# A change to a kernel

A Trainium2 kernel in raw Bass. Each change is traced through the code before it is run; then its result is given, and at the end why.

## The inputs

From the reference program:

~~~python
kernel_name = 'mk_adaln_d1_jaxref_r8_7af9f9'
~~~

The reference program's inputs, by name, type and shape:

~~~text
L0_attn_x: float32 [8, 512, 128]
L0_attn_ln_g: float32 [128]
L0_attn_ln_b: float32 [128]
L0_attn_W_qkv: float32 [128, 384]
L0_attn_b_qkv: float32 [384]
L0_attn_W_gate: float32 [128, 128]
L0_attn_b_gate: float32 [128]
L0_attn_W_proj: float32 [128, 128]
L0_attn_b_proj: float32 [128]
L0_ffn_w12: float32 [8, 512, 128]
L0_ffn_w3: float32 [8, 128, 256]
L0_ffn_gate_w: float32 [8, 128]
L0_c: float32 [8, 128]
L0_wmod: float32 [128, 768]
~~~

## The kernel

This version passes the check below. Parts that the changes do not touch are left out, as marked.

~~~python
import concourse.bass as bass
from concourse import mybir
from contextlib import ExitStack
import math
def adaln_block(nc, x, ln_g, ln_b, w_qkv, b_qkv, w_gate, b_gate, w_proj, b_proj, w12, w3, gate_w, c, wmod, out):
    fp32 = mybir.dt.float32
    f32r = mybir.dt.float32r
    ALU = mybir.AluOpType
    ACT = mybir.ActivationFunctionType
    AX = mybir.AxisListType
    B, T, D = x.shape
    NT = T // 128
    HEADS, DH = 16, D // 16
    E, H2, _ = w12.shape
    H = H2 // 2
    KH = H // 128
    EPS = 1e-5
    LN_EXP_SET = 6
    G_, LB_, BQ_, BK_, BV_, BG_, BP_, C_, GW_ = 0, 1, 2, 3, 4, 5, 6, 7, 7 + B
    NROWS = 7 + B + E
    SA, CA, GA, SB, CB, GB = range(6)
    M = E * KH
    DIFF = 11
    LINKS = 18
    FRONT_D = [[0], [1], [2, 3], [4], [5, 6], [7, 8], [9], [10, 11], [12], [13], [14], [15], [], [], [], []]
    LAG_J = 4
    LAG = 3
    RING = 4
    prob_dram = nc.dram_tensor("prob_scratch", (B, E, T), fp32).ap()
    ctx = ExitStack()
    with ctx:
        def sb(name, shape, dt=fp32):
            return ctx.enter_context(nc.sbuf_tensor(name, shape, dt))
        def sem(name):
            return ctx.enter_context(nc.semaphore(name))
        def two(name, shape, dt=fp32):
            return [sb(f"{name}{n}", shape, dt) for n in range(2)]
# ... lines 38 to 53 left out
        wqkv_g = sb("wqkv_g", [128, 3 * D])
        wgate_sb = sb("wgate_sb", [128, D])
        wproj_sb = sb("wproj_sb", [128, D])
        bias_qkv = sb("bias_qkv", [128, 3])
# ... lines 58 to 76 left out
        xn = two("xn", [128, NT, D])
        hT = two("hT", [128, T])
        sq = sb("sq", [128, T])
        expz = sb("expz", [128, T])
# ... lines 81 to 103 left out
        NW = 4
# ... lines 105 to 134 left out
        bank = [ctx.enter_context(nc.psum_tensor(f"bank{n}", [128, 512], fp32)) for n in range(8)]
        names = """x_first x_rest small_in wqkv_in wgate_in wproj_in wmod_in
            ident0 ident_ready consts selects cols_p cols_ready siluc modp setup_v biasp projp projj wsetup
            stats1_done meanvar1_done vareps1_done rstd1_done xn_done xnT_done hT_done hc_p z_p hc_done sg_done expz_done softplus_done shift_done
            sq_done var_p lnvar_done rstd2_done gm_p lngm_done invgm_done xh_done gate_done k_p v_p q_p
            tk_done uk_done k_done tq_done uq_done q_done vhi_done vlo_done ksum_done qk_done den_p lnden_done
            invden_done qn_done vrep_p kv_done kvsum_done qkvj_done y_p yT_done x2T_p x2_done
            cstats_done cmeanvar_done cvareps_done crstd_done cxn_done cxnT_done h2T_done h2hi_done h2lo_done
# ... lines 143 to 147 left out
        PRIMED = {"x2T_p", "x2_done", "outT_done", "outT_p",
                  "res_done"}
        def prime(eng, *names):
            for name in names:
                eng.sem_inc(s[name], 1)
        def wait(eng, name, count):
            if isinstance(count, int) and count <= 0:
                return
            eng.wait_ge(s[name], count + 1 if name in PRIMED else count)
        def pipelined(eng, step, lead=True):
            if lead:
                step(-1, 1, False, True, False)
            step(0, 0, True, True, False)
            with eng.Fori(1, B - 2, 2) as b:
                step(b, 1, True, True, True)
                step(b + 1, 0, True, True, True)
            step(B - 1, 1, True, False, True)
            step(B, 0, False, False, True)
        def lagged(b, p, i, lag, has_back, has_old, M=M):
            if i >= lag:
                return [(b, p, i - lag)] if has_back else []
            return [(b - 1, 1 - p, M + i - lag)] if has_old else []
        def lagged_j(b, p, j, lag, has_back, has_old):
            return lagged(b, p, j, lag, has_back, has_old, DH)
        def batch(buf, b):
            return buf[:, bass.ds(b * T, T)]
        def tiles(buf, b):
            return buf[:, bass.ds(b * NT, NT), :]
        def column(buf2d, b):
            return buf2d[:, bass.ds(b, 1)]
        @block.sync
        def _(sp):
# ... lines 180 to 184 left out
            sp.wait_ge(s["small_in"], 16 * 7)
            sp.dma_start(wgate_sb[:, :], w_gate).then_inc(s["wgate_in"], 16)
            sp.dma_start(wqkv_sb[:, :], w_qkv).then_inc(s["wqkv_in"], 16)
            sp.dma_start(x_all[:, 2 * NT:, :], x_t[:, 2 * NT:, :]).then_inc(s["x_rest"], 16)
            def load_expert(e, q):
                wait(sp, "w12T_p", e - 1)
                wait(sp, "w3T_p", e - 1)
                sp.dma_start(w12_nat[q][:, :, :], w12[bass.ds(e, 1)].rearrange("e (a p) d -> p (e a) d", p=128))\
                    .then_inc(s[f"w12_in{q}"], 16)
                sp.dma_start(w3_nat[q][:, :], w3[bass.ds(e, 1)].rearrange("e d h -> d (e h)"))\
                    .then_inc(s[f"w3_in{q}"], 16)
# ... lines 196 to 200 left out
            def spread(f):
                wait(sp, "probT_done", f + 1)
                sp.dma_start(prob_dram[bass.ds(f, 1)].rearrange("b e t -> (b e) t"), probT[:, :])\
                    .then_inc(s["prob_out"], 16)
                sp.wait_ge(s["prob_out"], 16 * (f + 1))
                sp.sem_inc(s["prob_passed"], 1)
                for e in range(E):
                    wait(sp, "pup_done", f * M + (e + 1 - RING) * KH)
                    sp.dma_start(batch(prob_row, e % RING),
                                 prob_dram[bass.ds(f, 1), e, :].to_broadcast([128, T])).then_inc(s[f"p_in{e % RING}"], 16)
            def store(b, p):
                wait(sp, "res_done", b + 1)
                sp.dma_start(out_t[:, bass.ds(b * NT, NT), :], out_sb[p]).then_inc(s["stored"], 16)
# ... lines 214 to 224 left out
        def _(pool):
# ... lines 226 to 247 left out
            def rstd_of(prefix, f, p):
                wait(pool, f"{prefix}meanvar_done", f + 1)
                wait(pool, f"{prefix}xn_done", f - 1)
                pool.tensor_tensor(vareps[p][:, :], meanvar[p][:, :, 1], eps_tiles[:, 0:NT], ALU.add)\
                    .then_inc(s[f"{prefix}vareps_done"], 1)
                wait(pool, f"{prefix}vareps_done", f + 1)
                pool.tensor_tensor(rstd[p][:, :], vareps[p][:, :], minus_half[:, 0:NT], ALU.pow)\
                    .then_inc(s[f"{prefix}rstd_done"], 1)
            pool.wait_ge(s["consts"], 4)
            def first_rstd_of(tokens, n):
                pool.wait_ge(s["meanvar1_done"], n)
                pool.tensor_tensor(first_vareps[:, tokens], first_meanvar[:, tokens, 1], eps_tiles[:, tokens], ALU.add)\
                    .then_inc(s["vareps1_done"], 1)
                pool.wait_ge(s["vareps1_done"], n)
                pool.tensor_tensor(first_rstd[:, tokens], first_vareps[:, tokens], minus_half[:, tokens], ALU.pow)\
                    .then_inc(s["rstd1_done"], 1)
            first_rstd_of(slice(0, 2 * NT), 1)
            def front_d(f, fp, i):
                if i == 1:
                    rstd_of("c", f, fp)
                if i == 11:
                    wait(pool, "route", f * LINKS + (DIFF + 1))
                    pool.tensor_tensor(ratio[:, :], euler[:, :], diff[:, :], ALU.pow).then_inc(s["ratio_done"], 1)
            def step_b(b, p, has_back, has_front, has_old):
                f, fp = b + 1, 1 - p
                for j in range(DH):
                    if j == 2 and has_back:
                        wait(pool, "ksum_done", b + 1)
                        wait(pool, "q_done", b + 1)
                        wait(pool, "den_p", b)
                        pool.tensor_tensor(qk[:, :], ksum[:, :], qT[p][:, :], ALU.mult).then_inc(s["qk_done"], 1)
                    if j == 4 and has_back:
                        wait(pool, "invden_done", b + 1)
                        pool.tensor_tensor(qn[p][:, :], qT[p][:, :], inv_den[:, :], ALU.mult)\
                            .then_inc(s["qn_done"], 1)
                    if j == 4 and has_front:
                        wait(pool, "rstd2_done", f + 1)
                        wait(pool, "q_p", f)
                        pool.tensor_tensor(xh[:, :], hc[:, :], rstd2[:, :], ALU.mult).then_inc(s["xh_done"], 1)
                    for pb, pp, pj in lagged_j(b, p, j, LAG_J, has_back, has_old):
                        wait(pool, "kvsum_done", pb * DH + (pj + 1))
                        wait(pool, "y_p", pb * DH + (pj + 1 - NW))
                        wait(pool, "qn_done", pb + 1)
                        pool.tensor_tensor(qkv_j[pj % NW][:, :], kvsum[pj % 2][:, :], qn[pp][:, :], ALU.mult)\
                            .then_inc(s["qkvj_done"], 1)
                    if j == 4 and has_front:
                        wait(pool, "invgm_done", f + 1)
                        wait(pool, "tq_done", f)
                        pool.tensor_tensor(gate[:, :], sg[:, :], inv_gm[:, :], ALU.mult).then_inc(s["gate_done"], 1)
                        if isinstance(f, int) and f == 0:
                            first_rstd_of(slice(2 * NT, B * NT), 2)
                    if not has_front:
                        for i in FRONT_D[j if has_back else DH + j]:
                            front_d(0, 0, i)
            pipelined(pool, step_b)
            def step_d(b, p, has_back, has_front, has_old):
                f, fp = b + 1, 1 - p
                for i in range(M):
                    for pb, pp, pi in lagged(b, p, i, LAG, has_back, has_old):
                        wait(pool, "silu_done", pb * M + (pi + 1))
                        wait(pool, "pup_done", pb * M + (pi + 1))
                        pool.tensor_tensor(act_h[pi % RING][:, :], act_h[pi % RING][:, :], pup[pi % 2][:, :], ALU.mult)\
                            .then_inc(s["hid_done"], 1)
                    if has_front:
                        front_d(f, fp, i)
            pipelined(pool, step_d, lead=False)
        @block.scalar
        def _(act):
            prime(act, "outT_done")
            act.dma_start(rows[G_:G_ + 1, :], ln_g.rearrange("(a d) -> a d", a=1)).then_inc(s["small_in"], 16)
            act.dma_start(rows[LB_:LB_ + 1, :], ln_b.rearrange("(a d) -> a d", a=1)).then_inc(s["small_in"], 16)
            act.dma_start(rows[BQ_:BQ_ + 3, :], b_qkv.rearrange("(a d) -> a d", a=3)).then_inc(s["small_in"], 16)
            act.dma_start(rows[BG_:BG_ + 1, :], b_gate.rearrange("(a d) -> a d", a=1)).then_inc(s["small_in"], 16)
            act.dma_start(rows[BP_:BP_ + 1, :], b_proj.rearrange("(a d) -> a d", a=1)).then_inc(s["small_in"], 16)
            act.dma_start(rows[C_:C_ + B, :], c).then_inc(s["small_in"], 16)
            act.dma_start(rows[GW_:GW_ + E, :], gate_w).then_inc(s["small_in"], 16)
            act.wait_ge(s["cols_ready"], 1)
            act.activation(silu_c[:, :], cols[:, C_:C_ + B], ACT.Silu).then_inc(s["siluc"], 1)
            act.wait_ge(s["projp"], 1)
            act.activation(proj_j[:, 0:DH // 2, :], bank[5][:, :].rearrange("p (b d) -> p b d", d=D), ACT.Copy)
            act.activation(proj_j[:, DH // 2:DH, :], bank[6][:, :].rearrange("p (b d) -> p b d", d=D), ACT.Copy)\
                .then_inc(s["projj"], 1)
            def prepare(e):
                wait(act, "w12T_p", e + 1)
                act.activation(w12_hi[:, bass.ds(e * H2, H2)], bank[3][:, :], ACT.Copy).then_inc(s["w12hi_done"], 1)
                wait(act, "w3T_p", e + 1)
                act.activation(w3_hi[:, bass.ds(e * H, H)], bank[4][:, 0:H], ACT.Copy)\
                    .then_inc(s["w3hi_done"], 1)
            def front_d(f, fp, i, to):
                if i == 5:
                    wait(act, "cxnT_done", f + 1)
                    wait(act, "h2lo_done", f - 1)
                    wait(act, "score_p", f - 1)
                    act.activation(hT[fp][:, :], to[:, :], ACT.Identity, bias=column(mod[:, SB, :], f),
                                   scale=column(mod[:, CB, :], f)).then_inc(s["h2T_done"], 1)
                if i == 8:
                    wait(act, "h2T_done", f + 1)
                    wait(act, "up_p", (f - 1) * M)
                    act.activation(h2_hi[fp][:, :], hT[fp][:, :], ACT.Copy).then_inc(s["h2hi_done"], 1)
                if i == 15:
                    wait(act, "probT_p", f + 1)
                    wait(act, "prob_out", 16 * f)
                    act.activation(probT[:, :], to[0:E, :], ACT.Copy).then_inc(s["probT_done"], 1)
            def step_b(b, p, has_back, has_front, has_old):
                f, fp = b + 1, 1 - p
                if has_front:
                    act.wait_ge(s["shift_done"], 1 if isinstance(f, int) and f < 2 else 2)
                    wait(act, "xnT_done", f - 1)
                    for t in range(NT):
                        last = act.activation(xn[fp][:, t, :], x_all[:, bass.ds(f * NT + t, 1), :], ACT.Identity,
                                              bias=column(first_shift, f * NT + t), scale=column(first_rstd, f * NT + t))
                    last.then_inc(s["xn_done"], 1)
                    act.wait_ge(s["wsetup"], 7)
                    wait(act, "xnT_done", f + 1)
                    wait(act, "z_p", f - 1)
                    act.activation(hT[fp][:, :], bank[0][:, :], ACT.Identity, bias=column(mod[:, SA, :], f),
                                   scale=column(mod[:, CA, :], f)).then_inc(s["hT_done"], 1)
                if has_front:
                    wait(act, "hc_p", f + 1)
                    wait(act, "xh_done", f)
                    act.activation(hc[:, :], bank[1][:, :], ACT.Copy).then_inc(s["hc_done"], 1)
                    wait(act, "var_p", f)
                    act.activation(sq[:, :], bank[1][:, :], ACT.Square).then_inc(s["sq_done"], 1)
                    if isinstance(f, int) and f == 0:
                        act.add_instruction(mybir.InstLoadActFuncSet(
                            name=nc.get_next_instruction_name(), act_func_set_id=LN_EXP_SET,
                            engine=mybir.EngineType.Activation))
                        act.wait_ge(s["setup_v"], 1)
                    wait(act, "z_p", f + 1)
                    act.activation(expz[:, :], bank[2][:, :], ACT.Exp, bias=minus_bg[:, :], scale=-1.0)\
                        .then_inc(s["expz_done"], 1)
                    wait(act, "expz_done", f + 1)
                    act.activation(expz[:, :], expz[:, :], ACT.Ln, bias=1.0).then_inc(s["softplus_done"], 1)
                if has_back:
                    wait(act, "den_p", b + 1)
                    act.activation(ln_den[:, :], bank[3][:, :], ACT.Ln, bias=eps_col[:, :]).then_inc(s["lnden_done"], 1)
                    wait(act, "lnden_done", b + 1)
                    wait(act, "qn_done", b)
                    act.activation(inv_den[:, :], ln_den[:, :], ACT.Exp, scale=-1.0).then_inc(s["invden_done"], 1)
                if has_front:
                    wait(act, "var_p", f + 1)
                    act.activation(ln_var[:, :], bank[1][:, :], ACT.Ln, bias=eps_col[:, :]).then_inc(s["lnvar_done"], 1)
                    wait(act, "softplus_done", f + 1)
                    wait(act, "gate_done", f)
                    act.activation(sg[:, :], expz[:, :], ACT.Exp, scale=-1.0).then_inc(s["sg_done"], 1)
                    wait(act, "lnvar_done", f + 1)
                    act.activation(rstd2[:, :], ln_var[:, :], ACT.Exp, scale=-0.5).then_inc(s["rstd2_done"], 1)
                if has_back:
                    prepare(b)
                if has_front:
                    wait(act, "gm_p", f + 1)
                    act.activation(ln_gm[:, :], bank[0][:, :], ACT.Ln, bias=eps_col[:, :]).then_inc(s["lngm_done"], 1)
                    wait(act, "lngm_done", f + 1)
                    act.activation(inv_gm[:, :], ln_gm[:, :], ACT.Exp, scale=-1.0).then_inc(s["invgm_done"], 1)
                if not has_front:
                    for i in range(6) if has_back else [M - 1]:
                        front_d(0, 0, i, bank[0])
                if has_old:
                    wait(act, "y_p", b * DH)
                    wait(act, "x2T_p", b - 1)
                    act.activation(yT[:, :], bank[7][:, :], ACT.Identity, bias=column(ga_bp, b - 1),
                                   scale=column(ga, b - 1)).then_inc(s["yT_done"], 1)
                if has_front:
                    wait(act, "v_p", f + 1)
                    wait(act, "vrep_p", f * DH - DH)
                    act.activation(v_hi[fp][:, :], bank[4][:, :], ACT.Identity, bias=bias_qkv[:, 2:3])\
                        .then_inc(s["vhi_done"], 1)
                if has_back and not has_front:
                    for i in range(6, M - 1):
                        front_d(0, 0, i, bank[0])
            pipelined(act, step_b)
            act.wait_ge(s["uk_done"], B)
            act.wait_ge(s["kv_done"], B * DH)
            act.wait_ge(s["vrep_p"], B * DH)
            def step_d(b, p, has_back, has_front, has_old):
                f, fp = b + 1, 1 - p
                for i in range(M):
                    for pb, pp, pi in lagged(b, p, i, LAG, has_back, has_old):
                        wait(act, "up_p", pb * M + (pi + 1))
                        wait(act, "hidlo_done", pb * M + (pi + 1 - RING))
                        act.activation(act_h[pi % RING][:, :], bank[pi % 2 * 2][:, :], ACT.Silu)\
                            .then_inc(s["silu_done"], 1)
                    for pb, pp, pi in lagged(b, p, i, LAG + 2, has_back, has_old):
                        wait(act, "hid_done", pb * M + (pi + 1))
                        wait(act, "down_p", pb * M + (pi + 1 - RING))
                        act.activation(hid_hi[pi % RING][:, :], act_h[pi % RING][:, :], ACT.Copy)\
                            .then_inc(s["hidhi_done"], 1)
                    if i == LAG + 4 and has_old:
                        wait(act, "down_p", b * M)
                        wait(act, "outT_p", b - 1)
                        act.activation(yT[:, :], bank[4 + (1 - p)][:, :], ACT.Copy, scale=column(gb, b - 1))\
                            .then_inc(s["outT_done"], 1)
                    if has_front:
                        front_d(f, fp, i, bank[6])
            pipelined(act, step_d, lead=False)
        @block.vector
        def _(dve):
            prime(dve, "x2_done", "res_done")
            def statistics(tokens):
                for t in tokens:
                    last = dve.bn_stats(first_stats[:, t, :], x_all[:, t, :])
                last.then_inc(s["stats1_done"], 1)
                dve.wait_ge(s["stats1_done"], 1 if tokens[0] == 0 else 2)
                for t in tokens:
                    last = dve.bn_aggr(first_meanvar[:, t, :], first_stats[:, t, :])
                last.then_inc(s["meanvar1_done"], 1)
            def shift(tokens, n):
                dve.wait_ge(s["rstd1_done"], n)
                dve.scalar_tensor_tensor(first_shift[:, tokens], first_meanvar[:, tokens, 0], -1.0,
                                         first_rstd[:, tokens], ALU.mult, ALU.mult).then_inc(s["shift_done"], 1)
            dve.wait_ge(s["x_first"], 16)
            statistics(range(0, 2 * NT))
            shift(slice(0, 2 * NT), 1)
            dve.memset(eps_col[:, :], EPS).then_inc(s["wsetup"], 1)
            dve.wait_ge(s["cols_p"], 1)
            dve.tensor_copy(cols[:, :], bank[0][:, 0:NROWS]).then_inc(s["cols_ready"], 1)
            dve.wait_ge(s["ident_ready"], 1)
            dve.tensor_scalar(centre[:, :], ident[:, :], -1.0 / D, 1.0, ALU.add, ALU.mult).then_inc(s["wsetup"], 1)
            dve.wait_ge(s["selects"], 4)
            dve.tensor_copy(sel_r[:, :, :], sel[:, :, :]).then_inc(s["wsetup"], 1)
            dve.tensor_copy(iota_e[:, :], iota_i[:, :]).then_inc(s["wsetup"], 1)
            dve.wait_ge(s["modp"], 1)
            dve.tensor_copy(mod[:, :, :], bank[1][:, 0:6 * B].rearrange("p (c b) -> p c b", b=B)).then_inc(s["wsetup"], 1)
            dve.wait_ge(s["wsetup"], 5)
            for ch in (CA, CB):
                dve.tensor_scalar(mod[:, ch, :], mod[:, ch, :], 1.0, None, ALU.add).then_inc(s["wsetup"], 1)
            dve.tensor_scalar(minus_bg[:, :], cols[:, BG_:BG_ + 1], -1.0, None, ALU.mult).then_inc(s["wsetup"], 1)
            g_raw = mod[:, GA:GB + 1:GB - GA, :]
            dve.tensor_scalar(g_sign[:, :, :], g_raw, 0.0, 2.0, ALU.is_ge, ALU.mult).then_inc(s["wsetup"], 1)
            dve.wait_ge(s["wsetup"], 9)
            dve.scalar_tensor_tensor(g_abs[:, :, :], g_sign[:, :, :], -1.0, g_raw, ALU.add, ALU.mult)\
                .then_inc(s["wsetup"], 1)
            dve.wait_ge(s["wsetup"], 10)
            dve.tensor_scalar(g_abs[:, :, :], g_abs[:, :, :], 0.25, None, ALU.max).then_inc(s["wsetup"], 1)
            dve.wait_ge(s["wsetup"], 11)
            dve.scalar_tensor_tensor(g_ab[:, :, :], g_sign[:, :, :], -1.0, g_abs[:, :, :], ALU.add, ALU.mult)\
                .then_inc(s["wsetup"], 1)
            dve.wait_ge(s["wsetup"], 12)
            dve.tensor_scalar(ga_bp[:, :], ga, cols[:, BP_:BP_ + 1], None, ALU.mult).then_inc(s["wsetup"], 1)
            dve.wait_ge(s["wqkv_in"], 16)
            dve.tensor_scalar(wqkv_g[:, :], wqkv_sb[:, :], cols[:, G_:G_ + 1], None, ALU.mult).then_inc(s["wsetup"], 1)
            dve.wait_ge(s["biasp"], 1)
            dve.tensor_tensor(bias_qkv[:, :], bank[4][:, 0:3], cols[:, BQ_:BQ_ + 3], ALU.add).then_inc(s["wsetup"], 1)
            dve.wait_ge(s["wsetup"], 15)
            dve.memset(stats[0][:, :, :], 0.0).then_inc(s["setup_v"], 1)
            dve.wait_ge(s["setup_v"], 1)
            def batch_stats(prefix, f, fp):
                for t in range(NT):
                    last = dve.bn_stats(stats[fp][:, t, :], x_all[:, bass.ds(f * NT + t, 1), :])
                last.then_inc(s[f"{prefix}stats_done"], 1)
                wait(dve, f"{prefix}stats_done", f + 1)
                wait(dve, f"{prefix}vareps_done", f - 1)
                dve.memset(spare[:, :], 0.0)
                for t in range(NT):
                    last = dve.bn_aggr(meanvar[fp][:, t, :], stats[fp][:, t, :])
                last.then_inc(s[f"{prefix}meanvar_done"], 1)
            def normalise(b, p, meanvar, rstd):
                for t in range(NT):
                    last = dve.tensor_scalar(xn[p][:, t, :], x_all[:, bass.ds(b * NT + t, 1), :],
                                             meanvar[:, t, 0:1], rstd[:, t:t + 1], ALU.subtract, ALU.mult)
                return last
            def prepare(e):
                w, w3 = bass.ds(e * H2, H2), bass.ds(e * H, H)
                wait(dve, "w12hi_done", e + 1)
                dve.tensor_tensor(w12_lo[:, w], bank[3][:, :], w12_hi[:, w].bitcast(fp32), ALU.subtract)\
                    .then_inc(s["w12lo_done"], 1)
                wait(dve, "w3hi_done", e + 1)
                dve.tensor_tensor(w3_lo[:, w3], bank[4][:, 0:H], w3_hi[:, w3].bitcast(fp32), ALU.subtract)\
                    .then_inc(s["w3lo_done"], 1)
            full = [128, NT, E]
            each = iota_e[:, :].unsqueeze(1).to_broadcast(full)
            def wide(t):
                return t[:, :].unsqueeze(2).to_broadcast(full)
            def route(f, first, ops):
                for n, op in enumerate(ops):
                    wait(dve, "route", f * LINKS + (first + n))
                    if first + n == DIFF + 1:
                        wait(dve, "ratio_done", f + 1)
                    op().then_inc(s["route"], 1)
            def first_max(scores, best, index, onehot):
                return [lambda: dve.tensor_reduce(best[:, :], scores[:, :, :], AX.X, ALU.max),
                        lambda: dve.tensor_tensor(rank[:, :, :], scores[:, :, :], wide(best), ALU.is_lt),
                        lambda: dve.scalar_tensor_tensor(rank[:, :, :], rank[:, :, :], float(E), each, ALU.mult,
                                                         ALU.add),
                        lambda: dve.tensor_reduce(index[:, :], rank[:, :, :], AX.X, ALU.min),
                        lambda: dve.tensor_tensor(onehot[:, :, :], each, wide(index), ALU.is_equal)]
# ... lines 534 to 544 left out
            def front_d(f, fp, i, to):
# ... lines 546 to 551 left out
                if i == 12:
                    wait(dve, "h2hi_done", f + 1)
                    wait(dve, "up_p", (f - 1) * M)
                    dve.tensor_tensor(h2_lo[fp][:, :], hT[fp][:, :], h2_hi[fp][:, :].bitcast(fp32),
                                      ALU.subtract).then_inc(s["h2lo_done"], 1)
                if i == 7:
# ... lines 558 to 565 left out
            def step_b(b, p, has_back, has_front, has_old):
                f, fp = b + 1, 1 - p
                for j in range(DH):
# ... lines 569 to 579 left out
                    if j == 0 and has_back:
                        wait(dve, "q_p", b + 1)
                        dve.scalar_tensor_tensor(tq[:, :], bank[2][:, :], bias_qkv[:, 0:1], gate[:, :],
                                                 ALU.add, ALU.mult).then_inc(s["tq_done"], 1)
                        wait(dve, "k_done", b + 1)
                        wait(dve, "qk_done", b)
                        dve.tensor_tensor_scan(ksum[:, :], kT[p][:, :], kT[p][:, :], 0.0, ALU.add, ALU.bypass)\
                            .then_inc(s["ksum_done"], 1)
                    if j == 1 and has_back:
                        wait(dve, "tq_done", b + 1)
                        dve.scalar_tensor_tensor(uq[:, :], tq[:, :], 0.0, tq[:, :], ALU.max, ALU.mult)\
                            .then_inc(s["uq_done"], 1)
# ... lines 592 to 608 left out
                        dve.scalar_tensor_tensor(v_lo[fp][:, :], bank[4][:, :], bias_qkv[:, 2:3],
                                                 v_hi[fp][:, :].bitcast(fp32), ALU.add, ALU.subtract)\
                            .then_inc(s["vlo_done"], 1)
                        wait(dve, "uk_done", f + 1)
                        dve.tensor_scalar(kT[fp][:, :], uk[:, :], EPS, None, ALU.add).then_inc(s["k_done"], 1)
                    if j == 7 and has_old:
                        wait(dve, "x2T_p", b)
                        dve.tensor_tensor(tiles(x_all, b - 1), bank[1][:, :].rearrange("p (n d) -> p n d", d=D),
                                          tiles(x_all, b - 1), ALU.add).then_inc(s["x2_done"], 1)
                    if not has_front:
                        for i in FRONT_D[j if has_back else DH + j]:
                            front_d(0, 0, i, bank[0])
            pipelined(dve, step_b)
            wait(dve, "x2_done", B)
            dve.sem_inc(s["stored"], 16)
            wait(dve, "q_done", B)
            wait(dve, "qkvj_done", B * DH)
            def step_d(b, p, has_back, has_front, has_old):
                f, fp = b + 1, 1 - p
                for i in range(M):
                    for pb, pp, pi in lagged(b, p, i, LAG, has_back, has_old):
                        e = pi // KH
                        wait(dve, "up_p", pb * M + (pi + 1))
                        wait(dve, f"p_in{e % RING}", pb * 32 + 16 * (e // RING + 1))
                        wait(dve, "hid_done", pb * M + (pi + 1 - 2))
                        dve.tensor_tensor(pup[pi % 2][:, :], bank[pi % 2 * 2 + 1][:, :], batch(prob_row, e % RING),
                                          ALU.mult).then_inc(s["pup_done"], 1)
                    for pb, pp, pi in lagged(b, p, i, LAG + 3, has_back, has_old):
                        wait(dve, "hidhi_done", pb * M + (pi + 1))
                        wait(dve, "down_p", pb * M + (pi + 1 - 2))
                        dve.tensor_tensor(hid_lo[pi % 2][:, :], act_h[pi % RING][:, :],
                                          hid_hi[pi % RING][:, :].bitcast(fp32), ALU.subtract)\
                            .then_inc(s["hidlo_done"], 1)
                    if has_front:
                        front_d(f, fp, i, bank[6])
                    if i == LAG + 7 and has_old:
                        wait(dve, "outT_p", b)
                        dve.wait_ge(s["stored"], 16 * b)
                        dve.tensor_tensor(out_sb[1 - p], bank[7][:, :].rearrange("p (n d) -> p n d", d=D),
                                          tiles(x_all, b - 1), ALU.add).then_inc(s["res_done"], 1)
            pipelined(dve, step_d, lead=False)
        @block.tensor
        def _(pe):
            prime(pe, "x2T_p", "outT_p")
            pe.wait_ge(s["selects"], 1)
            pe.wait_ge(s["wproj_in"], 16)
            for j in range(DH):
                last = pe.matmul(bank[5 + j // 4][:, j % 4 * D:(j % 4 + 1) * D], sel[:, j, :], wproj_sb[:, :],
                                 start=True, stop=True)
            last.then_inc(s["projp"], 1)
            pe.wait_ge(s["small_in"], 16 * 7)
            pe.wait_ge(s["ident_ready"], 1)
            pe.transpose(bank[0][:, 0:NROWS], rows[:, :], ident[0:NROWS, 0:NROWS]).then_inc(s["cols_p"], 1)
            pe.wait_ge(s["siluc"], 1)
            pe.wait_ge(s["wmod_in"], 16)
            for ch in range(6):
                last = pe.matmul(bank[1][:, ch * B:(ch + 1) * B], wmod_sb[:, ch * D:(ch + 1) * D], silu_c[:, :],
                                 start=True, stop=True)
            last.then_inc(s["modp"], 1)
            def transposes(prefix, b, p, to):
                wait(pe, f"{prefix}xn_done", b + 1)
                for t in range(NT):
                    last = pe.transpose(to[:, t * 128:(t + 1) * 128], xn[p][:, t, :], ident[:, :])
                last.then_inc(s[f"{prefix}xnT_done"], 1)
            def v_columns(b, p, j):
                pe.wait_ge(s["projj"], 1)
                wait(pe, "vlo_done", b + 1)
                wait(pe, "kv_done", b * DH + (j + 1 - 2))
                pe.matmul(bank[5 + j % 2][:, :], sel_r[:, j, :], v_hi[p][:, :], start=True, stop=False)
                pe.matmul(bank[5 + j % 2][:, :], sel_r[:, j, :], v_lo[p][:, :], start=False, stop=True)\
                    .then_inc(s["vrep_p"], 1)
            def project(b, j):
                wait(pe, "qkvj_done", b * DH + (j + 1))
                if j == 0:
                    wait(pe, "yT_done", b)
                pe.matmul(bank[7][:, :], proj_j[:, j, :], qkv_j[j % NW][:, :], start=(j == 0), stop=(j == DH - 1))\
                    .then_inc(s["y_p"], 1)
            def prepare(e, q):
                wait(pe, f"w12_in{q}", 8 * (e - q) + 16)
                for a in range(H2 // 128):
                    last = pe.transpose(bank[3][:, a * 128:(a + 1) * 128], w12_nat[q][:, a, :], ident[:, :])
                last.then_inc(s["w12T_p"], 1)
                wait(pe, f"w3_in{q}", 8 * (e - q) + 16)
                for k in range(KH):
                    last = pe.transpose(bank[4][:, k * 128:(k + 1) * 128], w3_nat[q][:, k * 128:(k + 1) * 128],
                                        ident[:, :])
                last.then_inc(s["w3T_p"], 1)
            def front_d(f, fp, i, to):
                if i == 4:
                    wait(pe, "probT_done", f)
                    transposes("c", f, fp, to)
                if i == 6:
                    wait(pe, "h2T_done", f + 1)
                    for t in range(NT):
                        last = pe.matmul(to[:, t * E:(t + 1) * E], hT[fp][:, t * 128:(t + 1) * 128],
                                         cols[:, GW_:GW_ + E], start=True, stop=True)
                    last.then_inc(s["score_p"], 1)
                if i == 15:
                    wait(pe, "route", (f + 1) * LINKS)
                    for t in range(NT):
                        last = pe.transpose(to[0:E, t * 128:(t + 1) * 128], prob[:, t, :], ident[:, :])
                    last.then_inc(s["probT_p"], 1)
            def step_b(b, p, has_back, has_front, has_old):
                f, fp = b + 1, 1 - p
                for j in range(DH):
                    for pb, pp, pj in lagged_j(b, p, j, LAG_J - 1, has_back, has_old):
                        v_columns(pb, pp, pj)
                    if j == 1 and has_front:
                        wait(pe, "lngm_done", f)
                        transposes("", f, fp, bank[0])
                    if j == 3 and has_back:
                        wait(pe, "qk_done", b + 1)
                        wait(pe, "tk_done", b + 1)
                        pe.matmul(bank[3][:, :], headsum[:, :], qk[:, :], start=True, stop=True)\
                            .then_inc(s["den_p"], 1)
                    if j == 2 and has_front:
                        wait(pe, "hT_done", f + 1)
                        wait(pe, "x2_done", b - 1)
                        pe.matmul(bank[1][:, :], centre[:, :], hT[fp][:, :], start=True, stop=True)\
                            .then_inc(s["hc_p"], 1)
                        if isinstance(f, int) and f == 0:
                            pe.wait_ge(s["wqkv_in"], 16)
                            pe.wait_ge(s["cols_ready"], 1)
                            for ch in range(3):
                                last = pe.matmul(bank[4][:, ch:ch + 1], wqkv_sb[:, ch * D:(ch + 1) * D],
                                                 cols[:, LB_:LB_ + 1], start=True, stop=True)
                            last.then_inc(s["biasp"], 1)
                        pe.wait_ge(s["wgate_in"], 16)
                        wait(pe, "tq_done", f)
                        pe.matmul(bank[2][:, :], wgate_sb[:, :], hT[fp][:, :], start=True, stop=True)\
                            .then_inc(s["z_p"], 1)
                    if j == 4 and has_back:
                        wait(pe, "lnden_done", b + 1)
                        wait(pe, "vlo_done", b + 1)
                        prepare(b, p)
                    if j == 3 and has_front:
                        wait(pe, "sq_done", f + 1)
                        pe.matmul(bank[1][:, :], mean_w[:, :], sq[:, :], start=True, stop=True)\
                            .then_inc(s["var_p"], 1)
                    if j == 4 and has_front:
                        wait(pe, "sg_done", f + 1)
                        pe.matmul(bank[0][:, :], mean_w[:, :], sg[:, :], start=True, stop=True)\
                            .then_inc(s["gm_p"], 1)
                    if j == 5 and has_front:
                        wait(pe, "xh_done", f + 1)
                        wait(pe, "w12lo_done", f)
                        pe.matmul(bank[3][:, :], wqkv_g[:, D:2 * D], xh[:, :], start=True, stop=True)\
                            .then_inc(s["k_p"], 1)
                        wait(pe, "w3lo_done", f)
                        pe.matmul(bank[4][:, :], wqkv_g[:, 2 * D:3 * D], xh[:, :], start=True, stop=True)\
                            .then_inc(s["v_p"], 1)
                    if j == 6 and has_front:
                        pe.matmul(bank[2][:, :], wqkv_g[:, 0:D], xh[:, :], start=True, stop=True)\
                            .then_inc(s["q_p"], 1)
                    if j == 6 and has_old:
                        wait(pe, "yT_done", b)
                        if has_front:
                            wait(pe, "lnvar_done", f + 1)
                        for t in range(NT):
                            last = pe.transpose(bank[1][:, t * 128:(t + 1) * 128], yT[:, t * 128:(t + 1) * 128],
                                                ident[:, :])
                        last.then_inc(s["x2T_p"], 1)
                    for pb, pp, pj in lagged_j(b, p, j, LAG_J + 2, has_back, has_old):
                        project(pb, pj)
                    if not has_front:
                        if has_back and j == 0:
                            wait(pe, "lngm_done", B)
                        for i in FRONT_D[j if has_back else DH + j]:
                            front_d(0, 0, i, bank[0])
            pipelined(pe, step_b)
            wait(pe, "lnden_done", B)
            wait(pe, "x2_done", B)
            wait(pe, "tk_done", B)
            wait(pe, "tq_done", B)
            wait(pe, "kv_done", B * DH)
            wait(pe, "yT_done", B)
            wait(pe, "vlo_done", B)
            def step_d(b, p, has_back, has_front, has_old):
                f, fp = b + 1, 1 - p
                for i in range(M):
                    for pb, pp, pi in lagged(b, p, i, LAG, has_back, has_old):
                        e, k = pi // KH, pi % KH
                        if pi == 0:
                            wait(pe, "probT_done", pb + 1)
                            wait(pe, "w12lo_done", E)
                            wait(pe, "w3lo_done", E)
                            wait(pe, "h2lo_done", pb + 1)
                        wait(pe, "silu_done", pb * M + (pi + 1 - 2))
                        wait(pe, "pup_done", pb * M + (pi + 1 - 2))
                        for half in range(2):
                            w = slice(e * H2 + half * H + k * 128, e * H2 + half * H + (k + 1) * 128)
                            o = bank[pi % 2 * 2 + half][:, :]
                            pe.matmul(o, w12_hi[:, w], h2_hi[pp][:, :], start=True, stop=False)
                            pe.matmul(o, w12_hi[:, w], h2_lo[pp][:, :], start=False, stop=False)
                            last = pe.matmul(o, w12_lo[:, w], h2_hi[pp][:, :], start=False, stop=True)
                        last.then_inc(s["up_p"], 1)
                    for pb, pp, pi in lagged(b, p, i, LAG + 4, has_back, has_old):
                        wait(pe, "hidlo_done", pb * M + (pi + 1))
                        if pi == 0:
                            wait(pe, "outT_done", pb - 1)
                        o = bank[4 + pp][:, :]
                        w = slice(pi * 128, (pi + 1) * 128)
                        pe.matmul(o, w3_hi[:, w], hid_hi[pi % RING][:, :], start=(pi == 0), stop=False)
                        pe.matmul(o, w3_lo[:, w], hid_hi[pi % RING][:, :], start=False, stop=False)
                        pe.matmul(o, w3_hi[:, w], hid_lo[pi % 2][:, :], start=False, stop=(pi == M - 1))\
                            .then_inc(s["down_p"], 1)
                    if i == LAG + 6 and has_old:
                        wait(pe, "outT_done", b)
                        wait(pe, "res_done", b - 1)
                        for t in range(NT):
                            last = pe.transpose(bank[7][:, t * 128:(t + 1) * 128], yT[:, t * 128:(t + 1) * 128],
                                                ident[:, :])
                        last.then_inc(s["outT_p"], 1)
                    if has_front:
                        front_d(f, fp, i, bank[6])
            pipelined(pe, step_d, lead=False)
_INS = ['L0_attn_x', 'L0_attn_ln_g', 'L0_attn_ln_b', 'L0_attn_W_qkv', 'L0_attn_b_qkv', 'L0_attn_W_gate', 'L0_attn_b_gate',
        'L0_attn_W_proj', 'L0_attn_b_proj', 'L0_ffn_w12', 'L0_ffn_w3', 'L0_ffn_gate_w', 'L0_c', 'L0_wmod']
_OUTS = [((8, 512, 128), 'float32')]
def kernel(**inputs):
    import numpy as _np
    import concourse.bacc as _bacc
    from concourse import mybir as _mybir
    from concourse.bass_utils import run_bass_kernel_spmd as _run
    nc = _bacc.Bacc("TRN2", target_bir_lowering=False, num_devices=1)
    arrays, args = {}, []
    for name in _INS:
        a = _np.ascontiguousarray(inputs[name])
        if a.dtype.kind in "iu":
            a = a.astype(_np.int64)
        arrays[f"in_{name}_dram"] = a
        args.append(nc.dram_tensor(f"in_{name}_dram", a.shape, _mybir.dt.from_np(a.dtype), kind="ExternalInput").ap())
    for i, (shape, dtype) in enumerate(_OUTS):
        dt = _mybir.dt.from_np(_np.dtype(dtype))
        args.append(nc.dram_tensor(f"out_{i}_dram", shape, dt, kind="ExternalOutput").ap())
    adaln_block(nc, *args)
    r = _run(nc, [arrays], core_ids=[0])
    got = tuple(r.results[0][f"out_{i}_dram"] for i in range(len(_OUTS)))
    return got[0]
~~~

## The check

Each version is built for the chip and then run in the instruction-level simulator with its race detector on. The run must end, and the outputs must be finite and agree with the reference within bounds. A version can fail by a data race, a semaphore race, a deadlock, NaN or inf, wrong values, a read of memory that it has not written, or a refusal by the build. The simulator fills memory that was never written with NaN and refuses most reads of bytes that still belong to an earlier tile.

## Change 1, to the kernel above

~~~diff
--- before.py
+++ after.py
@@ -372,7 +372,7 @@
                         act.add_instruction(mybir.InstLoadActFuncSet(
                             name=nc.get_next_instruction_name(), act_func_set_id=LN_EXP_SET,
                             engine=mybir.EngineType.Activation))
-                        act.wait_ge(s["setup_v"], 1)
+                        act.wait_ge(s["wsetup"], 8)
                     wait(act, "z_p", f + 1)
                     act.activation(expz[:, :], bank[2][:, :], ACT.Exp, bias=minus_bg[:, :], scale=-1.0)\
                         .then_inc(s["expz_done"], 1)
@@ -408,6 +408,7 @@
                     act.activation(yT[:, :], bank[7][:, :], ACT.Identity, bias=column(ga_bp, b - 1),
                                    scale=column(ga, b - 1)).then_inc(s["yT_done"], 1)
                 if has_front:
+                    act.wait_ge(s["setup_v"], 1)
                     wait(act, "v_p", f + 1)
                     wait(act, "vrep_p", f * DH - DH)
                     act.activation(v_hi[fp][:, :], bank[4][:, :], ACT.Identity, bias=bias_qkv[:, 2:3])\
@@ -726,6 +727,10 @@
                         wait(pe, "x2_done", b - 1)
                         pe.matmul(bank[1][:, :], centre[:, :], hT[fp][:, :], start=True, stop=True)\
                             .then_inc(s["hc_p"], 1)
+                        pe.wait_ge(s["wgate_in"], 16)
+                        wait(pe, "tq_done", f)
+                        pe.matmul(bank[2][:, :], wgate_sb[:, :], hT[fp][:, :], start=True, stop=True)\
+                            .then_inc(s["z_p"], 1)
                         if isinstance(f, int) and f == 0:
                             pe.wait_ge(s["wqkv_in"], 16)
                             pe.wait_ge(s["cols_ready"], 1)
@@ -733,10 +738,6 @@
                                 last = pe.matmul(bank[4][:, ch:ch + 1], wqkv_sb[:, ch * D:(ch + 1) * D],
                                                  cols[:, LB_:LB_ + 1], start=True, stop=True)
                             last.then_inc(s["biasp"], 1)
-                        pe.wait_ge(s["wgate_in"], 16)
-                        wait(pe, "tq_done", f)
-                        pe.matmul(bank[2][:, :], wgate_sb[:, :], hT[fp][:, :], start=True, stop=True)\
-                            .then_inc(s["z_p"], 1)
                     if j == 4 and has_back:
                         wait(pe, "lnden_done", b + 1)
                         wait(pe, "vlo_done", b + 1)
~~~

### Trace

1. The hunks in order.
 - ACT `step_b`, f = 0: the wait before the first Exp changes from `setup_v` ≥ 1 to `wsetup` ≥ 8. The Exp reads `bank[2]` and `minus_bg`.
 - ACT `step_b`, has_front: `act.wait_ge(s["setup_v"], 1)` now stands before the `v_hi` activation, which reads `bank[4]` and `bias_qkv`.
 - PE `step_b`, j == 2: the `wgate_in` wait, the `tq_done` wait and the z matmul (`bank[2]`, `wgate_sb`, `hT`) move ahead of the bias matmuls.
 - PE, same place: the old copy of those lines after `biasp` is removed. Nothing is lost or duplicated.

2. Does `wsetup` ≥ 8 cover `minus_bg`? The DVE increments count as follows: eps_col 1, centre 2, sel_r 3, iota_e 4, mod 5, CA 6, CB 7, minus_bg 8, g_sign 9, g_abs 10 and 11, g_ab 12, ga_bp 13, wqkv_g 14, bias_qkv 15. All come from the one DVE queue, which the Trainium skill's VectorE and TensorE pages describe as strict FIFO, so value 8 means that the minus_bg write has completed. `eps_col` is item 1, so the Ln biases are covered too. No second engine is printed incrementing `wsetup`. This wait serves its own reader.

3. Is the z matmul safe when earlier? In step(-1), f = 0, `wait(pe, "hT_done", 1)` precedes it, `wgate_in` ≥ 16 is still waited, and `tq_done` with count 0 is skipped. No earlier printed access touches `bank[2]`; setup uses banks 0, 1, 5 and 6. SP issues the wgate load before the wqkv load, with no need for PE progress. For f ≥ 1 the only difference is none at all, since the bias block is f = 0 only.

4. Can the new order form a cycle? ACT's Exp needs DVE item 8, which follows `modp`, incremented before PE enters `step_b`. ACT's later `setup_v` needs item 15, hence `biasp`; PE issues that at j == 2 after z and without waiting on the Exp. No cycle appears.

5. Which ACT reads lie between the old and new place of `setup_v`? They are Exp (`minus_bg`), Ln and Exp on `expz`, Ln with `eps_col`, sg, rstd2, ln_gm and inv_gm. `ga_bp` and `ga` are read only with has_old, first in step(1), after step(-1) has passed `setup_v`. ACT's own operands are covered.

6. Did other engines borrow the old wait? PE at j == 5, f = 0, runs `wait(pe, "xh_done", 1)`, skips `w12lo_done` 0, then reads `wqkv_g[:, D:2 * D]`. `wqkv_g` is DVE item 14. Formerly the chain was item 15, `setup_v`, ACT's Exp, `rstd2_done`, Pool's xh, `xh_done`, PE. After the change `rstd2_done` 1 is incremented before ACT waits on `setup_v`, so only items 1 to 8 reach PE along that path.

7. Does another PE wait replace it? In step(-1): j = 1 waits `xn_done` 1, which goes back to `shift_done` 1, an early DVE write; j = 2 waits `hT_done` (`wsetup` ≥ 7), and x2_done with count -2 is skipped; then `wqkv_in` (the DMA, not the DVE product) and `cols_ready`; j = 3 `sq_done`; j = 4 `sg_done`; j = 5 `xh_done`. v_columns with its `vlo_done` and `projj` waits does not run in this step. Pool's xh waits `rstd2_done` 1 and skips `q_p` 0; its `invgm_done` wait and the second first_rstd_of come after xh. None carries item 14.

8. Could the omitted Pool setup lines carry it? They precede `first_rstd_of`, which xn, hT and thus `biasp` depend on. A Pool wait there for item 15 would be circular, so item 15 certainly is not ordered. Item 14 alone cannot be excluded from unseen lines.

9. Item 15 has its own hazard. DVE reads `bank[4][:, 0:3]` for `bias_qkv` after `biasp`. PE then runs the v matmul, `pe.matmul(bank[4][:, :], wqkv_g[:, 2 * D:3 * D]...)`, after `xh_done` 1 and a skipped `w3lo_done` 0. Nothing makes it follow the DVE read: a write after read in one bank, and possibly a PE and DVE bank collision, which the PSUM page says must be guarded by semaphore. Real timing probably puts DVE first, but that is distance rather than order.

10. The j = 6 q matmul also reads `wqkv_g`. Its write of `bank[2]` is ordered after the Exp through softplus, sg and xh. The `v_hi` read itself is covered by the relocated wait.

11. The counts and the deadlock check close. The lost transitive ordering does not: `wqkv_g` write against the k matmul's read is met first, then the `bank[4]` read against the v matmul's write. The forecast is a data race reported in step(-1).

Verdict before the run: it fails with a data race (chance of passing: 8 in 100).

### Result

The version failed with a data race.

~~~text
RaceCondition: Single-core race (core 0)
READ(wqkv_g) without proper synchronization with prior op WRITE(wqkv_g) which is DVE instruction #32, but this READ is only synchronized with DVE instructions through #26.
Prior Instruction I-1889 : DVE TensorScalarPtr wait:S[s_wqkv_in]>=16 out=[dt.float32@wqkv_g_set:[[384, 128], [1, 384]]] in=[dt.float32@wqkv_sb_set:[[384, 128], [1, 384]], dt.float32@cols_set:[[23, 128], [1, 1]]] op0=AluOpType.mult reverse0=False op1=AluOpType.bypass reverse1=False apply_transpose=False is_tensor_scalar_addr=False is_scalar_tensor_tensor=False is_tensor_tensor_scan=False negate_second_output=False  update:S[s_wsetup]++1
Current Instruction I-3319 :  PE Matmult wait:S[s_xh_done]>=1 out=[dt.float32@bank3_set:[[512, 128], [1, 512]]] in=[dt.float32@xh_set:[[512, 128], [1, 512]], dt.float32@wqkv_g_set+128:[[384, 128], [1, 128]]] start_tensor_calc=True stop_tensor_calc=True tile_size=(128, 128) tile_position=(0, 0)  update:S[s_k_p]++1
~~~

## Trying a fix

Step 6 found the reported read, and step 9 the second hazard behind it. I-3319 is the `bank[3]` k matmul, waiting only on `xh_done` ≥ 1. It reaches DVE #26; I-1889, the `wqkv_g` write, is #32. PE needs its own `setup_v` wait, covering both.

~~~diff
--- before.py
+++ after.py
@@ -752,4 +752,6 @@
                             .then_inc(s["gm_p"], 1)
                     if j == 5 and has_front:
+                        if isinstance(f, int) and f == 0:
+                            pe.wait_ge(s["setup_v"], 1)
                         wait(pe, "xh_done", f + 1)
                         wait(pe, "w12lo_done", f)
~~~

DVE waits for `wsetup` ≥ 15 before the memset that raises `setup_v`, so the new wait orders both the `wqkv_g` write and the `bank[4]` bias read before the k, v and q matmuls. PE has issued `biasp` at j == 2, three iterations earlier, so no cycle closes. The remaining risk is another reader that borrowed the old ACT wait, likely only in left-out lines. Chance of passing: 91 in 100.

The patched version passed the check.

The passing run confirms that the `setup_v` wait gives PE the missing order, and no deadlock or later race appeared; the patched version was not run on a chip. It cures the fault. The k matmul also waits for the `bank[4]` read that fills `bias_qkv`, which among the matmuls only the v matmul must follow, but the z matmul's earlier place and the Exp's weaker wait remain. The bank hazard had no run of its own. The forecast's "likely only in left-out lines" was a guess about unseen readers.

## Why change 1 failed

A consumer on another engine needs an ordered path from the writer's completion, and a writer on another engine needs one from an earlier reader of the same bytes. The rule comes from the code and the message; the Trainium skill's architecture page calls unsynchronised concurrent access to the same memory a real hazard.

In the starting kernel, ACT's `setup_v` wait before the first Exp protected both PE uses, the k matmul's read of `wqkv_g` and the v matmul's write of `bank[4]`, through `rstd2_done`, Pool's xh and `xh_done`. After the change that path carries only `wsetup` ≥ 8, and the `wqkv_g` write is item 14. Whether a chip's timing would give stale weights was not run.

The trace in hindsight. The forecast was right. Steps 6 and 7 decided it: "only items 1 to 8 reach PE along that path", and no other PE wait carries item 14. Step 2 is inexact about its source: strict FIFO is stated on the TensorE and PSUM pages. Its increment count is right.

Step 8 is wrong that item 14 "cannot be excluded": the left-out Pool lines precede `first_rstd_of`, and DVE waits for `rstd1_done` in its first `shift` before any `wsetup` increment, so a Pool wait there for item 14 would be circular too. Step 9's second fault, the `bias_qkv` read of `bank[4]` against the v matmul, was not reported, but follows from the code. The patched version lacks it, since its new wait precedes both matmuls. Step 9's likely timing was not run.

To carry over. When a wait is weakened or moved later on one engine, follow each increment issued after its old place, up to where the old order holds again, to readers and writers on other engines. Check both the data they read and the memory they overwrite, PSUM banks included, since they may have relied on the old wait transitively.
